# A change to a kernel

A Trainium2 kernel in raw Bass. Each change is traced through the code before it is run; then its result is given, and at the end why.

## The inputs

From the reference program:

~~~python
kernel_name = 'mk_gnn_preln_d4_gnn_r8_c5aa60'
~~~

The reference program's inputs, by name, type and shape:

~~~text
x: float32 [6250, 48]
src: int32 [206250]
dst: int32 [206250]
edge_attr_40: float32 [206250, 40]
edge_type_4: int32 [206250]
edge_type_8: int32 [206250]
edge_weight: float32 [206250]
edge_weight1: float32 [206250, 1]
node_type_119: int32 [6250]
node_vec: float32 [6250]
L0_gnn_W1: float32 [48, 40]
L0_gnn_b1: float32 [48]
L0_gnn_W2: float32 [48, 48]
L0_gnn_b2: float32 [48]
L0_gnn_emb: float32 [119, 32]
L0_gnn_adaptW: float32 [32, 32]
L0_gnn_gamma: float32 [48]
L0_gnn_beta: float32 [48]
L1_gnn_W: float32 [192, 48]
L1_gnn_b: float32 [48]
L2_gnn_weight1: float32 [8, 48, 48]
L2_gnn_weight2: float32 [8, 48, 48]
L2_gnn_bias1: float32 [48]
L2_gnn_bias2: float32 [48]
~~~

## The kernel

This version passes the check below. Parts that the changes do not touch are left out, as marked.

~~~python
import concourse.bass as bass
from concourse import mybir
from contextlib import ExitStack
import numpy as np
fp32 = mybir.dt.float32
bf16 = mybir.dt.bfloat16
i32 = mybir.dt.int32
ALU = mybir.AluOpType
ACT = mybir.ActivationFunctionType
AX = mybir.AxisListType
P = 128
N = 6250
H = 48
E = 206250
R = 40
G = 32
NTYPE = 119
NREL1, NREL2 = 4, 8
NT = -(-N // P)
NP = NT * P
T = 16
CH = T * P
NC = -(-E // CH)
EP = NC * CH
NE = NC * T
ITEMS = NC + NT - 1
# ... lines 27 to 35 left out
def allocate(nc, ctx):
    m = Memory()
    def sb(name, shape, dt=fp32):
        return ctx.enter_context(nc.sbuf_tensor(name, shape, dt))
# ... lines 40 to 49 left out
    m.acc = sb("acc", [P, NT, H + 2])
    m.emb = sb("emb_rows", [P, NT, 2 * G])
    m.mult = sb("mult", [P, NT])
    m.rdeg = sb("rdeg", [P, NT])
    m.iota = sb("iota", [P, P])
    m.node = sb("node", [P, NT])
# ... lines 56 to 59 left out
    m.sfirst = sb("sfirst", [1, NC], i32)
    m.slast = sb("slast", [1, NC], i32)
    m.dfirst = sb("dfirst", [1, NC], i32)
    m.dlast = sb("dlast", [1, NC], i32)
    m.stat = sb("stat", [P, 4, NT])
    m.square = sb("square", [P, H])
    m.zero = sb("zero_bf", [P, 512], bf16)
# ... lines 67 to 75 left out
    m.sp_turns, m.pool_turns, m.pe_turns, m.dve_turns = (
        ctx.enter_context(nc.semaphore(n)) for n in ("sp_turns", "pool_turns", "pe_turns", "dve_turns"))
# ... lines 78 to 92 left out
def over_steps(eng, total, ring, step):
# ... lines 94 to 96 left out
    with eng.Fori(1, rounds) as v:
        u = eng.snap(v, min_val=1, max_val=rounds - 1)
# ... lines 99 to 102 left out
def over_chunks(eng, chunk, ring=2):
    over_steps(eng, NC, ring, chunk)
def before(n, least):
    return isinstance(n, int) and n < least
def col(n):
    return bass.ds(n, 1) if not isinstance(n, int) else slice(n, n + 1)
def over_items(eng, k, first, last, c, item):
    at = bass.ds(c, 1) if not isinstance(c, int) else slice(c, c + 1)
    lo = eng.value_load(first[0:1, at], min_val=0, max_val=NT - 1)
    hi = eng.value_load(last[0:1, at], min_val=0, max_val=NT - 1)
    with eng.Fori(lo, hi + 1) as v:
        item(eng.snap(k, min_val=0, max_val=NC + NT), eng.snap(v, min_val=0, max_val=NT - 1))
        eng.reg_add(k, k, 1)
    return hi
def cols(c, n=T):
    return bass.ds(c * n, n) if not isinstance(c, int) else slice(c * n, (c + 1) * n)
class Chain:
    def __init__(self, eng, sem, base=0):
        self.eng, self.sem, self.base, self.n = eng, sem, base, 0
# ... lines 122 to 125 left out
def layer_norm(nc, dve, link, m, src, out, scratch, var_ready, std_ready, nth, gamma=None, beta=None):
# ... lines 127 to 129 left out
    link(nc.vector.tensor_scalar(mean, mean, -1.0 / H, None, ALU.mult))
    link(nc.vector.tensor_tensor(out, src, wide(mean), ALU.add))
    link(nc.vector.tensor_tensor(scratch, out, out, ALU.mult))
    link(nc.vector.reduce_sum(var, scratch, AX.X))
    nc.vector.tensor_scalar(var, var, 1.0 / H, EPS, ALU.mult, ALU.add).then_inc(var_ready, 1)
    dve.wait_ge(std_ready, nth)
    link(nc.vector.reciprocal(var, m.stat[:, 2, :]))
    link(nc.vector.tensor_tensor(out, out, wide(var), ALU.mult))
    if gamma is None:
        link(nc.vector.tensor_scalar(out, out, 0.0, None, ALU.max))
    else:
        feat = lambda a: a.unsqueeze(1).to_broadcast([P, NT, H])
        link(nc.vector.tensor_tensor(out, out, feat(gamma), ALU.mult))
        link(nc.vector.tensor_tensor(out, out, feat(beta), ALU.add))
def split(nc, link, hi, mid, lo, x, rest):
    link(nc.vector.tensor_copy(hi, x))
    link(nc.vector.tensor_tensor(rest, x, hi, ALU.subtract))
# ... lines 147 to 151 left out
def sort_buffers(nc, ctx, m, name):
# ... lines 153 to 163 left out
    sem = lambda n: ctx.enter_context(nc.semaphore(name + n))
    b.counted, b.summed, b.prod_ready, b.added = sem("counted"), sem("summed"), sem("prod_ready"), sem("added")
    return b
def sort_places(nc, dve, link, b, raw, bucket_raw, out):
# ... lines 168 to 170 left out
    for t in range(NT):
        link(nc.vector.tensor_scalar(b.mask, b.bucket, float(t), 0.0, ALU.is_equal, ALU.add,
                                     accum_out=b.count[:, t:t + 1]))
    nc.vector.engine_nop().then_inc(b.counted, 1)
    dve.wait_ge(b.summed, 1)
    link(nc.vector.tensor_copy(b.offset[:, :], b.before_ps[:, :]))
    link(nc.vector.tensor_tensor_scan(b.end[:, :], b.one[:, 0:NT], b.total_ps[:, :], 0.0, ALU.mult, ALU.add))
    link(nc.vector.tensor_tensor(b.offset[:, 1:NT], b.offset[:, 1:NT], b.end[:, 0:NT - 1], ALU.add))
    for t in range(NT):
        link(nc.vector.tensor_scalar(b.mask, b.bucket, float(t), None, ALU.is_equal))
        link(nc.vector.tensor_tensor_scan(b.scan, b.one, b.mask, b.offset[:, t:t + 1], ALU.mult, ALU.add))
        if t >= 2:
            dve.wait_ge(b.added, t)
        nc.vector.tensor_tensor(b.prod[t % 2], b.scan, b.mask, ALU.mult).then_inc(b.prod_ready, 1)
# ... lines 185 to 187 left out
def sort_adds(nc, pool, b):
    nc.gpsimd.memset(b.place, -1.0).then_inc(b.added, 1)
    for t in range(NT):
        pool.wait_ge(b.prod_ready, t + 1)
        pool.wait_ge(b.added, t + 1)
        nc.gpsimd.tensor_tensor(b.place, b.place, b.prod[t % 2], ALU.add).then_inc(b.added, 1)
# ... lines 194 to 199 left out
def load(nc, ctx, m, ins, dram):
    raw_src, raw_dst = raw_views(m)
    _, after, tile_a, tile_b, diff = carve(m, [NE], [NE], [NE], [NE], [NE])
    after = after.bitcast(i32)
# ... lines 204 to 207 left out
    sem = lambda n: ctx.enter_context(nc.semaphore(n))
    dst_in, rest_in, iotas, dchain, worst_ready, worst_row = (
        sem("dst_in"), sem("rest_in"), sem("iotas"), sem("load_chain"), sem("worst_ready"), sem("worst_row"))
    with nc.Block() as block:
# ... lines 212 to 220 left out
        def _(pool):
            nc.gpsimd.iota(icol[:, :], [[1, P]], 0, 0)
            nc.gpsimd.iota(inode[:, :], [[P, NT]], 0, 1)
            nc.gpsimd.iota(ibase[:, :], [[P, NT]], 0, 0).then_inc(iotas, 1)
        @block.vector
        def _(dve):
            link = Chain(dve, dchain)
            dve.wait_ge(iotas, 1)
            nc.vector.tensor_copy(m.iota[:, :], icol[:, :])
            nc.vector.tensor_copy(m.iota_bf[:, :], icol[:, :])
            nc.vector.tensor_copy(m.base[:, :], ibase[:, :])
            nc.vector.memset(m.zero[:, :], 0.0)
            nc.vector.memset(m.ones[:, :], 1.0)
            link(nc.vector.tensor_copy(m.node[:, :], inode[:, :]))
            number = m.node[:, 0:1]
            nc.vector.tensor_scalar(m.lower[:, :], m.iota[:, :], number, None, ALU.is_gt)
            nc.vector.tensor_scalar(m.ident_bf[:, :], m.iota_bf[:, :], number, None, ALU.is_equal)
            link(nc.vector.tensor_scalar(m.ident[:, :], m.iota[:, :], number, None, ALU.is_equal))
# ... lines 239 to 250 left out
def reorder(nc, ctx, m, ins, dram):
# ... lines 252 to 254 left out
    spot_all = m.acc[:, :, :].rearrange("p j f -> p (j f)")[:, 0:NE].bitcast(i32)
    spot = ctx.enter_context(nc.sbuf_tensor("spot", [P, T], i32))
    b = sort_buffers(nc, ctx, m, "r_")
    sem = lambda n: ctx.enter_context(nc.semaphore(n))
    dchain, attr_in, filled, scattered, fields_in, dst_out, placed = (
        sem("r_chain"), sem("r_attr"), sem("r_filled"), sem("r_scattered"), sem("r_fields"), sem("r_dst"), sem("r_placed"))
    buffer_free = sem("r_free")
    def flag(eng):
        return eng.value_load(m.unsorted[0:1, 0:1], min_val=0, max_val=1)
    with nc.Block() as block:
        @block.sync
        def _(sp):
            with sp.If(flag(sp)), nc.allow_non_contiguous_dma(reason="the general path"):
                sp.wait_ge(placed, 1)
                with sp.Fori(0, NC) as v:
                    c = sp.snap(v, min_val=0, max_val=NC - 1)
                    sp.wait_ge(buffer_free, c + 1)
                    sp.sem_inc(m.sp_turns, 1)
                    sp.dma_start(edge[:, :, 0:R], ins.attr.rearrange("(c p t) r -> p c t r", p=P, t=T)[:, col(c), :, :]
                                 .rearrange("p c t r -> p (c t) r")).then_inc(attr_in, 16)
                sp.wait_ge(buffer_free, NC + 1)
                with sp.Fori(0, NC) as v:
                    c = sp.snap(v, min_val=0, max_val=NC - 1)
# ... lines 278 to 282 left out
                sp.wait_ge(fields_in, 16 * NC * len(fields))
# ... lines 284 to 292 left out
        def _(dve):
            with dve.If(flag(dve)):
                link = Chain(dve, dchain)
                sort_places(nc, dve, link, b, raw_dst, spot_all, spot_all)
                nc.vector.engine_nop().then_inc(placed, 1)
                with dve.Fori(0, NC) as v:
                    c = dve.snap(v, min_val=0, max_val=NC - 1)
# ... lines 300 to 305 left out
        def _(pool):
            with pool.If(flag(pool)):
                sort_adds(nc, pool, b)
                pool.sem_inc(buffer_free, 1)
                with pool.Fori(0, NC) as v:
                    c = pool.snap(v, min_val=0, max_val=NC - 1)
                    pool.wait_ge(filled, c + 1)
                    pool.sem_inc(m.pool_turns, 1)
                    for t in range(T):
                        nc.gpsimd.indirect_dma_start(
                            out=dram.sorted, out_offset=bass.IndirectOffsetOnAxis(ap=spot[:, t:t + 1], axis=0),
                            in_=edge[:, t, :], in_offset=None).then_inc(scattered, 16)
                    pool.wait_ge(scattered, c * (16 * T) + 16 * T)
                    pool.sem_inc(buffer_free, 1)
def setup(nc, ctx, m, ins, dram):
# ... lines 321 to 325 left out
    edge0, tiles = sb("edge0", [1, NC]), sb("tiles", [1, NC])
    iitem, item, item_chunk = sb("iitem", [1, ITEMS], i32), sb("item", [1, ITEMS]), sb("item_chunk", [1, ITEMS])
    iedge = sb("iedge", [1, NC], i32)
    draw = sb("draw", [1, 2, NC], i32)
# ... lines 330 to 333 left out
    sem = lambda n: ctx.enter_context(nc.semaphore(n))
# ... lines 335 to 337 left out
    var_ready, std_ready, dchain, cut_ready, angle, item_ready, base_ready = (
        sem("var0"), sem("std0"), sem("setup_chain"), sem("cut_ready"), sem("angle"), sem("item_ready"), sem("base_ready"))
    wide48 = lambda a: a.unsqueeze(2).to_broadcast([P, NT, H])
    with nc.Block() as block:
        @block.sync
        def _(sp):
            with nc.allow_non_contiguous_dma(reason="small arrays, once"):
# ... lines 345 to 349 left out
                sp.dma_start(m.mult[:, :], ins.mult).then_inc(x_in, 16)
# ... lines 351 to 355 left out
        def _(pool):
            nc.gpsimd.iota(iedge[:, :], [[CH, NC]], 0, 0)
            nc.gpsimd.iota(iitem[:, :], [[1, ITEMS]], 0, 0).then_inc(iotas, 1)
# ... lines 359 to 361 left out
            for j in range(NT):
                nc.gpsimd.indirect_dma_start(
                    out=m.emb[:, j, :], out_offset=None, in_=dram.emb,
                    in_offset=bass.IndirectOffsetOnAxis(ap=ztype[:, j:j + 1], axis=0)).then_inc(emb_rows_in, 16)
        @block.tensor
        def _(pe):
# ... lines 368 to 371 left out
            nc.tensor.matmul(ps_base[:, :], m.ones[0:1, :], item[:, :], start=True, stop=True).then_inc(base_ready, 1)
# ... lines 373 to 378 left out
        def _(dve):
            link = Chain(dve, dchain)
# ... lines 381 to 384 left out
            link(nc.vector.scalar_tensor_tensor(m.row1[:, :], m.dstf[:, :], float(NREL1), m.row1[:, :], ALU.mult, ALU.add))
            link(nc.vector.scalar_tensor_tensor(m.row2[:, :], m.srcf[:, :], float(NREL2), m.row2[:, :], ALU.mult, ALU.add))
# ... lines 387 to 390 left out
            link(nc.vector.scalar_tensor_tensor(angles, m.w[:, :], -1.0, m.w[:, :], ALU.mult, ALU.max))
            link(nc.vector.tensor_scalar(angles, angles, CUTOFF, None, ALU.min))
            nc.vector.tensor_scalar(m.cut[:, :], angles, -float(np.pi) / CUTOFF, HALFPI,
                                    ALU.mult, ALU.add).then_inc(angle, 1)
            link(nc.vector.tensor_scalar(inside, m.w[:, :], CUTOFF, 0.5, ALU.is_lt, ALU.mult))
            dve.wait_ge(cut_ready, 1)
            link(nc.vector.scalar_tensor_tensor(m.cut[:, :], m.cut[:, :], 1.0, inside, ALU.add, ALU.mult))
            dve.wait_ge(iotas, 1)
            nc.vector.tensor_copy(item[:, :], iitem[:, :])
            link(nc.vector.tensor_copy(edge0[:, :], iedge[:, :]))
            grid = m.work[0:1, 0:NC * NT].rearrange("p (c b) -> p c b", b=NT)
            tile_end = b.end[0:1, :].unsqueeze(1).to_broadcast([1, NC, NT])
            for out in (m.sfirst, m.slast):
                if out is m.slast:
                    link(nc.vector.tensor_scalar(edge0[:, :], edge0[:, :], float(CH - 1), None, ALU.add))
                link(nc.vector.tensor_tensor(grid, tile_end, edge0[0:1, :].unsqueeze(2).to_broadcast([1, NC, NT]),
# ... lines 407 to 409 left out
            link(nc.vector.tensor_tensor(tiles[:, :], tiles[:, :], item[:, 0:NC], ALU.add))
            grid = m.work[0:1, 0:(ITEMS * NC + 1) // 2 * 1].bitcast(bf16)[:, 0:ITEMS * NC].rearrange("p (k c) -> p k c", c=NC)
            link(nc.vector.tensor_tensor(grid, tiles[0:1, :].unsqueeze(1).to_broadcast([1, ITEMS, NC]),
                                         item[0:1, :].unsqueeze(2).to_broadcast([1, ITEMS, NC]), ALU.is_lt))
            link(nc.vector.reduce_sum(item_chunk[:, :], grid, AX.X))
            link(nc.vector.tensor_copy(m.ichunk[:, :], item_chunk[:, :]))
            link(nc.vector.tensor_tensor(item[:, :], item[:, :], item_chunk[:, :], ALU.subtract))
            nc.vector.tensor_copy(m.itile[:, :], item[:, :]).then_inc(item_ready, 1)
            dve.wait_ge(base_ready, 1)
            link(nc.vector.tensor_scalar(m.ibase[:, :], ps_base[:, :], float(P), None, ALU.mult))
# ... lines 420 to 423 left out
            link(nc.vector.tensor_tensor(rows[:, :, 0:H], m.h[:, :, :], wide48(m.mult[:, :]), ALU.mult))
            dve.wait_ge(emb_rows_in, 16 * NT)
            link(nc.vector.tensor_copy(rows[:, :, H:H + G], m.emb[:, :, G:2 * G]))
            link(nc.vector.tensor_copy(rows[:, :, H + G], m.mult[:, :]))
# ... lines 428 to 432 left out
def layer0_edges(nc, ctx, m, ins, dram):
    attr, dr0, dr1, onehot, z, rec0, rec1 = carve(
        m, [4, 512], [CH], [CH], [CH // 2], [2, 512], [T, REC], [T, REC])
    onehot = onehot.bitcast(bf16)
# ... lines 437 to 441 left out
    pb = lambda n, s: ctx.enter_context(nc.psum_tensor(n, s, fp32))
# ... lines 443 to 445 left out
    sem = lambda n: ctx.enter_context(nc.semaphore(n))
# ... lines 447 to 450 left out
    onehot_ready, onehot_free, chunk_items = sem("onehot_ready"), sem("onehot_free"), sem("chunk_items")
# ... lines 452 to 455 left out
    with nc.Block() as block:
        @block.sync
        def _(sp):
# ... lines 459 to 463 left out
            def loads(dst_row, attributes):
                def chunk(c, u, s):
                    if not before(c, 2):
                        sp.wait_ge(chunk_items, c - 1)
                        sp.sem_inc(m.sp_turns, 1)
                    sp.dma_start(drow[s], dst_row.rearrange("(c e) -> c e", e=CH)[col(c), :]
                                 .to_broadcast([P, CH])).then_inc(drow_in[s], 16)
                    for g in range(4):
                        if not before(c, 1):
                            sp.wait_ge(z_ready, c * 4 + (g - 3))
                            sp.sem_inc(m.sp_turns, 1)
                        attributes(c, g)
                over_chunks(sp, chunk)
            unsorted = sp.value_load(m.unsorted[0:1, 0:1], min_val=0, max_val=1)
            def whole_quarter(c, g):
                sp.dma_start(attr[0:R, g, :], laid[:, col(c), g, :].rearrange("r c e -> r (c e)")).then_inc(attr_in[g], 16)
            def tile_by_tile(c, g):
# ... lines 481 to 484 left out
                sp.sem_inc(attr_in[g], 16)
# ... lines 486 to 490 left out
        def _(pe):
            pe.wait_ge(weights_in, 48)
            pe.wait_ge(ones_set, 1)
            pe.sem_inc(onehot_free, 2)
            with pe.register("k_edges") as k:
                pe.reg_mov(k, 0)
                def chunk(c, u, s):
                    def hidden(g):
                        pe.wait_ge(attr_in[g], c * 16 + 16)
                        pe.sem_inc(m.pe_turns, 1)
                        if not (before(c, 1) and g < 2):
                            pe.wait_ge(silu_done, c * 4 + (g - 1))
                            pe.sem_inc(m.pe_turns, 1)
                        nc.tensor.matmul(z_ps[0:H, g % 2, :], w1T[:, :], attr[0:R, g, :],
                                         start=True, stop=True).then_inc(z_ready, 1)
                    def gates(g):
# ... lines 507 to 509 left out
                        for t in range(4):
                            last = nc.tensor.matmul(gate_ps[:, 4 * g + t, 0:H], z[0:H + 1, g % 2, t * P:(t + 1) * P],
                                                    w2T[:, :], start=True, stop=True)
                        if g == 3:
                            last.then_inc(gate_ready, 1)
# ... lines 515 to 521 left out
                    for b in range(4):
                        nc.tensor.matmul(rows_ps[:, 4 * b:4 * b + 4, :].rearrange("p t f -> p (t f)"),
                                         m.zero[:, 0:P], m.zero[:, :], start=True, stop=False)
                    def item(k, j):
                        for half in (0, 1):
                            pe.wait_ge(onehot_ready, k * 2 + (half + 1))
                            for t in range(half * T // 2, (half + 1) * T // 2):
                                for a in range(3):
                                    last = nc.tensor.matmul(
                                        rows_ps[:, t, 0:TW], onehot[:, t * P:(t + 1) * P],
                                        m.t0[:, col(j), a, 0:TW].rearrange("p j f -> p (j f)"), start=False, stop=False)
                            last.then_inc(onehot_free, 1)
                    over_items(pe, k, m.dfirst, m.dlast, c, item)
                    for b in range(4):
                        last = nc.tensor.matmul(rows_ps[:, 4 * b:4 * b + 4, :].rearrange("p t f -> p (t f)"),
                                                m.zero[:, 0:P], m.zero[:, :], start=False, stop=True)
                    last.then_inc(rows_ready, 1)
# ... lines 539 to 553 left out
        def _(dve):
            nc.vector.memset(z[0:64, :, :], 1.0).then_inc(ones_set, 1)
            with dve.register("k_edges") as k:
                dve.reg_mov(k, 0)
                def chunk(c, u, s):
                    dve.wait_ge(drow_in[s], u * 16 + 16)
                    def item(k, j):
                        for half in (0, 1):
                            part = slice(half * CH // 2, (half + 1) * CH // 2)
                            dve.wait_ge(onehot_free, k * 2 + (half + 1))
                            nc.vector.tensor_scalar(onehot[:, part], drow[s][:, part], m.node[:, col(j)], None,
                                                    ALU.is_equal).then_inc(onehot_ready, 1)
                    over_items(dve, k, m.dfirst, m.dlast, c, item)
# ... lines 567 to 573 left out
                    nc.vector.tensor_tensor(rec[s][:, :, H:2 * H], rows_ps[:, :, 0:H],
                                            m.cut[:, cols(c)].unsqueeze(2).to_broadcast([P, T, H]),
                                            ALU.mult).then_inc(rows_scaled, 1)
                    dve.wait_ge(gate_ready, c + 1)
                    dve.wait_ge(rows_scaled, c + 1)
                    nc.vector.tensor_tensor(rec[s][:, :, 0:H], gate_ps[:, :, 0:H], rec[s][:, :, H:2 * H],
                                            ALU.mult).then_inc(rec_ready, 1)
                over_chunks(dve, chunk)
        @block.gpsimd
        def _(pool):
            def chunk(c, u, s):
                pool.wait_ge(rec_ready, c + 1)
                pool.wait_ge(rows_copied, c + 1)
                pool.sem_inc(m.pool_turns, 1)
                for t in range(T):
                    nc.gpsimd.indirect_dma_start(
                        out=dram.rec, out_offset=bass.IndirectOffsetOnAxis(ap=place[s][:, t:t + 1], axis=0),
                        in_=rec[s][:, t, :], in_offset=None).then_inc(scattered[s], 16)
            over_chunks(pool, chunk)
            pool.wait_ge(scattered[0], 16 * T * ((NC + 1) // 2))
            pool.wait_ge(scattered[1], 16 * T * (NC // 2))
def layer0_sums(nc, ctx, m, dram):
    PART = H + 2
# ... lines 597 to 600 left out
    rec, onehot, onehotT = (r0, r1, r2, r3), [tiles(a) for a in (o0, o1, o2, o3)], [tiles(a) for a in (t0, t1)]
# ... lines 602 to 606 left out
    local, adapt, total = sb("local", [P, 2, T]), sb("adapt", [P, 2, T]), sb("total", [P, PART])
    pb = lambda n, s, d=fp32: ctx.enter_context(nc.psum_tensor(n, s, d))
    tr_ps, emb_ps, sum_ps = pb("tr_ps", [P, 2, T, P], bf16), pb("emb_ps", [P, 2, T, G]), pb("sum_ps", [P, 2, 512])
    sem = lambda n: ctx.enter_context(nc.semaphore(n))
    rec_in = [sem(f"rec_in{i}") for i in range(4)]
    ones_set, local_ready, onehot_ready, tr_ready, tr_copied, kept, emb_ready = (
        sem("c_ones"), sem("c_local"), sem("c_onehot"), sem("c_tr"), sem("c_copied"), sem("c_kept"), sem("c_emb"))
    prod_ready, adapt_ready, scaled_ready, msg_ready, sum_ready, total_ready, acc_done = (
        sem("c_prod"), sem("c_adapt"), sem("c_scaled"), sem("c_msg"), sem("c_sum"), sem("c_total"), sem("c_acc"))
    hi_ready, rest_ready, mid_ready, lo_ready = sem("c_hi"), sem("c_rest"), sem("c_mid"), sem("c_lo")
    RING = 4
    HALF = (slice(0, T // 2), slice(T // 2, T))
    with nc.Block() as block:
        @block.sync
        def _(sp):
            def item(k, u, s):
                c = sp.value_load(m.ichunk[0:1, col(k)], min_val=0, max_val=NC - 1)
                if not before(k, 4):
                    sp.wait_ge(msg_ready, k * 2 - 6)
                    sp.sem_inc(m.sp_turns, 1)
                    sp.wait_ge(kept, k * 3 - 9)
                    sp.sem_inc(m.sp_turns, 1)
                sp.dma_start(rec[s % RING].rearrange("p t f -> p (t f)"),
                             dram.rec.rearrange("(c p t) f -> p c (t f)", p=P, t=T)[:, col(c), :]
                             .rearrange("p c f -> p (c f)")).then_inc(rec_in[s % RING], 16)
            over_steps(sp, ITEMS, RING, item)
        def arrived(eng, k, u, s):
            eng.wait_ge(rec_in[s % RING], u * 16 + 16)
        @block.vector
        def _(dve):
# ... lines 637 to 639 left out
            nc.vector.memset(m.acc[:, :, :], 0.0).then_inc(acc_done, 1)
            nc.vector.engine_nop().then_inc(ones_set, 1)
            def build(k, u, s):
                arrived(dve, k, u, s)
                nc.vector.tensor_scalar(local[:, s % 2, :], rec[s % RING][:, :, SRC], m.ibase[:, col(k)], None,
                                        ALU.subtract).then_inc(local_ready, 1)
                dve.wait_ge(local_ready, k + 1)
                if not before(k, 4):
                    dve.wait_ge(sum_ready, k - 3)
                for g in (0, 1):
                    nc.vector.tensor_tensor(onehot[s % RING][:, HALF[g], :],
                                            m.iota_bf[:, :].unsqueeze(1).to_broadcast([P, T // 2, P]),
                                            local[:, s % 2, HALF[g]].unsqueeze(2).to_broadcast([P, T // 2, P]),
                                            ALU.is_equal).then_inc(onehot_ready, 1)
            def adapted(k, s):
                r = rec[s % RING]
# ... lines 656 to 658 left out
                nc.vector.tensor_tensor(prod[s % 2], emb_ps[:, s % 2, :, :], r[:, :, 2 * H:2 * H + G],
                                        ALU.mult).then_inc(prod_ready, 1)
# ... lines 661 to 666 left out
            def add_up(k, s, j):
                dve.wait_ge(sum_ready, k + 1)
                dve.wait_ge(acc_done, k + 1)
                nc.vector.reduce_sum(total[:, :], sum_ps[:, s % 2, 0:3 * PART].rearrange("p (a f) -> p f a", f=PART),
                                     AX.X).then_inc(total_ready, 1)
                dve.wait_ge(total_ready, k + 1)
                acc = m.acc[:, col(j), :].rearrange("p j f -> p (j f)")
                nc.vector.tensor_tensor(acc, acc, total[:, :], ALU.add).then_inc(acc_done, 1)
            def item_tile(k):
                return dve.value_load(m.itile[0:1, col(k)], min_val=0, max_val=NT - 1)
            def item(k, u, s):
# ... lines 678 to 684 left out
                if not before(k, 3):
                    add_up(k - 3, s + 1, j)
            over_steps(dve, ITEMS, RING, item)
            end = ITEMS % RING
# ... lines 689 to 691 left out
            for k in (3, 2, 1):
                add_up(ITEMS - k, end + 4 - k, item_tile(ITEMS - k))
        @block.gpsimd
        def _(pool):
            pool.wait_ge(ones_set, 1)
            def message(k, s):
                r = rec[s % RING]
# ... lines 699 to 701 left out
                nc.gpsimd.tensor_tensor(scaled[s % 2], r[:, :, H:2 * H],
                                        adapt[:, s % 2, :].unsqueeze(2).to_broadcast([P, T, H]),
                                        ALU.mult).then_inc(scaled_ready, 1)
                nc.gpsimd.tensor_copy(msg[s % 2][:, :, H], r[:, :, 2 * H + G]).then_inc(msg_ready, 1)
                pool.wait_ge(scaled_ready, k + 1)
                nc.gpsimd.tensor_tensor(msg[s % 2][:, :, 0:H], scaled[s % 2], r[:, :, 0:H],
                                        ALU.add).then_inc(msg_ready, 1)
# ... lines 709 to 714 left out
            def item(k, u, s):
# ... lines 716 to 718 left out
            over_steps(pool, ITEMS, RING, item)
            rest_of(ITEMS - 1, ITEMS % RING + 3)
        @block.scalar
        def _(act):
            act.wait_ge(ones_set, 1)
            def high_part(k, s):
                act.wait_ge(msg_ready, k * 2 + 2)
                if not before(k, 2):
                    act.wait_ge(sum_ready, k - 1)
# ... lines 728 to 731 left out
            def item(k, u, s):
                c = act.value_load(m.ichunk[0:1, col(k)], min_val=0, max_val=NC - 1)
# ... lines 734 to 736 left out
                for to, field in ((s_src, SRC), (s_row1, ROW1), (s_w, WEIGHT)):
                    nc.scalar.copy(to[:, cols(c)], rec[s % RING][:, :, field]).then_inc(kept, 1)
# ... lines 739 to 746 left out
                    high_part(k - 1, s + 3)
            over_steps(act, ITEMS, RING, item)
            end = ITEMS % RING
            middle_part(ITEMS - 2, end + 2)
            high_part(ITEMS - 1, end + 3)
            middle_part(ITEMS - 1, end + 3)
        @block.tensor
        def _(pe):
            def sums(k, s):
                pe.wait_ge(lo_ready, k + 1)
                if not before(k, 2):
                    pe.wait_ge(acc_done, k)
                for t in range(T):
                    last = nc.tensor.matmul(sum_ps[:, s % 2, 0:3 * PART], onehot[s % RING][:, t, :],
                                            parts[s % 2][:, t, :, :].rearrange("p a f -> p (a f)"),
                                            start=(t == 0), stop=(t == T - 1))
                last.then_inc(sum_ready, 1)
            def item(k, u, s):
                if not before(k, 3):
                    sums(k - 3, s + 1)
                for g in (0, 1):
                    pe.wait_ge(onehot_ready, k * 2 + (g + 1))
                    if not before(k, 2):
                        pe.wait_ge(tr_copied, k * 2 + (g - 3))
                    for t in range(T)[HALF[g]]:
                        last = nc.tensor.transpose(tr_ps[:, s % 2, t, :], onehot[s % RING][:, t, :], m.ident_bf[:, :])
                    last.then_inc(tr_ready, 1)
                j = pe.value_load(m.itile[0:1, col(k)], min_val=0, max_val=NT - 1)
                if not before(k, 2):
                    pe.wait_ge(prod_ready, k - 1)
                for g in (0, 1):
                    pe.wait_ge(tr_copied, k * 2 + (g + 1))
                    for t in range(T)[HALF[g]]:
                        for a in range(3):
                            last = nc.tensor.matmul(emb_ps[:, s % 2, t, :], onehotT[s % 2][:, t, :],
                                                    m.emb3[:, col(j), a * G:(a + 1) * G].rearrange("p j f -> p (j f)"),
                                                    start=(a == 0), stop=(a == 2))
                last.then_inc(emb_ready, 1)
            over_steps(pe, ITEMS, RING, item)
            for k in (3, 2, 1):
                sums(ITEMS - k, ITEMS % RING + 4 - k)
RING = 4
def tile_of(a, j):
    return a[:, col(j), :].rearrange("p j f -> p (j f)")
def finished_tiles(eng, done, last, step):
    lo = eng.snap(done, min_val=0, max_val=NT - 1)
    with eng.If(lo < last):
        with eng.Fori(lo, last) as v:
            step(eng.snap(v, min_val=0, max_val=NT - 2))
        eng.reg_mov(done, last)
def tile_norm(nc, dve, link, m, j, h, var_ready, std_ready):
    x, square = tile_of(m.x, j), m.square[:, :]
    mean, var, std = (m.stat[:, i, col(j)] for i in (0, 1, 2))
    link(nc.vector.reduce_sum(mean, x, AX.X))
    link(nc.vector.tensor_scalar(mean, mean, -1.0 / H, None, ALU.mult))
    link(nc.vector.tensor_scalar(h, x, mean, None, ALU.add))
    link(nc.vector.tensor_tensor(square, h, h, ALU.mult))
    link(nc.vector.reduce_sum(var, square, AX.X))
    nc.vector.tensor_scalar(var, var, 1.0 / H, EPS, ALU.mult, ALU.add).then_inc(var_ready, 1)
    dve.wait_ge(std_ready, j + 1)
    link(nc.vector.reciprocal(var, std))
    return nc.vector.tensor_scalar(h, h, var, 0.0, ALU.mult, ALU.max)
def tile_root(nc, act, m, j, var_ready, std_ready):
    act.wait_ge(var_ready, j + 1)
    nc.scalar.activation(m.stat[:, 2, col(j)], m.stat[:, 1, col(j)], ACT.Sqrt).then_inc(std_ready, 1)
def gather_sums(nc, ctx, m, name, table, rows, weight, key, first, last_tile, nodes):
    *got, onehot, rest = carve(m, *[[T, H]] * RING, [T, P], [WORK - RING * T * H - T * P])
    node = nodes(nc, ctx, m, rest)
    sb = lambda n, s, d=fp32: ctx.enter_context(nc.sbuf_tensor(name + n, s, d))
    row = [sb(f"row{i}", [P, T], i32) for i in range(RING)]
    local = sb("local", [P, T])
# ... lines 818 to 825 stand in the diff
        def _(sp):
            node.sync(sp)
        @block.scalar
        def _(act):
            node.scalar_begins(act)
            done = ctx.enter_context(act.register(name + "act_done"))
            act.reg_mov(done, 0)
            def finished(c):
                last = act.value_load(last_tile[0:1, col(c)], min_val=0, max_val=NT - 1)
                finished_tiles(act, done, last, lambda j: node.scalar(act, j))
            def chunk(c, u, s):
                if not before(u, 1):
                    act.wait_ge(gathered[s], u * (16 * T))
                nc.scalar.copy(row[s][:, :], rows[:, cols(c)]).then_inc(row_ready, 1)
                if not before(c, RING):
                    finished(c - RING)
            over_chunks(act, chunk, RING)
            for c in range(NC - RING, NC):
                finished(c)
            node.scalar(act, NT - 1)
        @block.gpsimd
        def _(pool):
# ... lines 848 to 854 stand in the diff
                        out=got[s][:, t, :], out_offset=None, in_=table,
                        in_offset=bass.IndirectOffsetOnAxis(ap=row[s][:, t:t + 1], axis=0)).then_inc(gathered[s], 16)
            over_chunks(pool, chunk, RING)
        @block.vector
# ... lines 859 to 867 stand in the diff
                    dve.wait_ge(gathered[s], u * (16 * T) + 16 * T)
                    dve.sem_inc(m.dve_turns, 1)
                    def item(k, j):
# ... lines 871 to 912 stand in the diff
assert NG * GN == NT
def node_layer1(nc, ctx, m, ins, dram):
    scratch, hT, y = carve(m, [NT, H], [GN, P], [GN, NREL1 * H])
    sb = lambda n, s, d=fp32: ctx.enter_context(nc.sbuf_tensor(n, s, d))
    gamma, beta, w = sb("gamma", [P, H]), sb("beta", [P, H]), sb("w_rel", [H, NREL1 * H])
    pb = lambda n, s: ctx.enter_context(nc.psum_tensor(n, s, fp32))
    hT_ps, y_ps = pb("hT_ps", [P, 8, P]), pb("y_ps", [P, 8, 256])
    sem = lambda n: ctx.enter_context(nc.semaphore(n))
    in_sem, var_ready, std_ready, dchain, h_ready = sem("n1_in"), sem("n1_var"), sem("n1_std"), sem("n1_chain"), sem("n1_h")
    tr_ready, tr_copied, y_ready, y_copied, y_out = sem("n1_tr"), sem("n1_trc"), sem("n1_y"), sem("n1_yc"), sem("n1_out")
    wide = lambda a: a.unsqueeze(2).to_broadcast([P, NT, H])
    with nc.Block() as block:
        @block.sync
        def _(sp):
            sp.dma_start(gamma[:, :], ins.gamma.to_broadcast([P, H])).then_inc(in_sem, 16)
            sp.dma_start(beta[:, :], ins.beta.to_broadcast([P, H])).then_inc(in_sem, 16)
            sp.dma_start(w[:, :].rearrange("i (r o) -> i r o", o=H), ins.W.rearrange("(r i) o -> i r o", i=H)).then_inc(in_sem, 16)
            for q in range(NG):
                sp.wait_ge(y_copied, q + 1)
                sp.dma_start(dram.tab1.rearrange("(j p r) f -> p j (r f)", p=P, r=NREL1)[:, q * GN:(q + 1) * GN, :],
                             y).then_inc(y_out, 16)
            sp.wait_ge(y_out, 16 * NG)
        @block.scalar
        def _(act):
            for n in (1, 2, 3):
                square_root(nc, act, m, var_ready, std_ready, n)
        @block.vector
        def _(dve):
            link = Chain(dve, dchain)
            total, count = m.stat[:, 3, :], m.stat[:, 1, :]
            dve.wait_ge(in_sem, 48)
            link(nc.vector.tensor_scalar(total, m.acc[:, :, H], 1e-8, None, ALU.max))
            link(nc.vector.reciprocal(total, total))
            link(nc.vector.tensor_tensor(m.acc[:, :, 0:H], m.acc[:, :, 0:H], wide(total), ALU.mult))
            link(nc.vector.tensor_tensor(m.acc[:, :, 0:H], m.acc[:, :, 0:H], m.h[:, :, :], ALU.add))
            layer_norm(nc, dve, link, m, m.acc[:, :, 0:H], m.h[:, :, :], scratch, var_ready, std_ready, 1,
                       gamma[:, :], beta[:, :])
            link(nc.vector.tensor_tensor(m.x[:, :, :], m.x[:, :, :], m.h[:, :, :], ALU.add))
            nc.vector.tensor_scalar(count, m.acc[:, :, H + 1], 1.0, None, ALU.max).then_inc(var_ready, 1)
            dve.wait_ge(std_ready, 2)
            link(nc.vector.reciprocal(m.rdeg[:, :], m.stat[:, 2, :]))
            layer_norm(nc, dve, link, m, m.x[:, :, :], m.h[:, :, :], scratch, var_ready, std_ready, 3)
            nc.vector.engine_nop().then_inc(h_ready, 1)
            for q in range(NG):
                dve.wait_ge(tr_ready, q + 1)
                nc.vector.tensor_copy(hT[0:H, :, :], hT_ps[0:H, 0:GN, :]).then_inc(tr_copied, 1)
                dve.wait_ge(y_ready, q + 1)
                if q:
                    dve.wait_ge(y_out, 16 * q)
                nc.vector.tensor_copy(y, y_ps[:, 0:GN, 0:NREL1 * H]).then_inc(y_copied, 1)
        @block.tensor
        def _(pe):
            pe.wait_ge(h_ready, 1)
            for q in range(NG):
                for t in range(GN):
                    last = nc.tensor.transpose(hT_ps[0:H, t, :], m.h[:, q * GN + t, :], m.ident[:, :])
                last.then_inc(tr_ready, 1)
                pe.wait_ge(tr_copied, q + 1)
                if q:
                    pe.wait_ge(y_copied, q)
                for t in range(GN):
                    last = nc.tensor.matmul(y_ps[:, t, 0:NREL1 * H], hT[0:H, t, :], w[:, :], start=True, stop=True)
                last.then_inc(y_ready, 1)
class Node:
    tensor = None
def layer2_table(ins, dram):
    def nodes(nc, ctx, m, work):
        NPAIR = NREL2 // 2
        hT, mid, y = work[:, 0:P], work[:, P:5 * P], work[:, 5 * P:5 * P + NREL2 * H]
        h = work[:, 5 * P + NREL2 * H:5 * P + NREL2 * H + H]
        sb = lambda n, s, d=fp32: ctx.enter_context(nc.sbuf_tensor(n, s, d))
        bias = sb("n2_bias", [P, H])
        wa, wb, ba = sb("wa", [H, NREL2 * H]), sb("wb", [2 * H, NPAIR, 2 * H]), sb("ba", [2 * H, 1])
        pb = lambda n: ctx.enter_context(nc.psum_tensor(n, [P, 512], fp32))
        hT_ps, mid_ps, y_ps = pb("n2_hT_ps"), pb("mid_ps"), pb("n2_y_ps")
        sem = lambda n: ctx.enter_context(nc.semaphore(n))
        in_sem, z_ready, var_ready, std_ready, dchain, h_ready = (
# ... lines 990 to 993 left out
        node = Node()
        def sync(sp):
# ... lines 996 to 1002 left out
            with sp.Fori(0, NT) as v:
                j = sp.snap(v, min_val=0, max_val=NT - 1)
                sp.wait_ge(y_moved, j + 2)
                sp.sem_inc(m.sp_turns, 1)
                sp.dma_start(tile_of(dram.tab2.rearrange("(j p r) f -> p j (r f)", p=P, r=NREL2), j), y).then_inc(y_free, 16)
            sp.wait_ge(y_free, 16 * NT + 16)
        def scalar_begins(act):
            act.wait_ge(in_sem, 80)
            act.sem_inc(tr_copied, 1)
            act.sem_inc(y_moved, 1)
# ... lines 1013 to 1025 left out
        def vector(dve, j):
            link = Chain(dve, dchain, j * 8)
            link(nc.vector.tensor_tensor(tile_of(m.x, j), tile_of(m.x, j), tile_of(m.acc[:, :, 0:H], j), ALU.add))
            link(nc.vector.tensor_tensor(tile_of(m.x, j), tile_of(m.x, j), bias[:, :], ALU.add))
            dve.wait_ge(tr_copied, j + 1)
            tile_norm(nc, dve, link, m, j, h, var_ready, std_ready).then_inc(h_ready, 1)
            assert link.n == 8
        def tensor_begins(pe):
            pe.wait_ge(in_sem, 80)
        def tensor(pe, j):
            pe.wait_ge(h_ready, j + 1)
            pe.sem_inc(m.pe_turns, 1)
            nc.tensor.transpose(hT_ps[0:H, 0:P], h, m.ident[:, :]).then_inc(tr_ready, 1)
            pe.wait_ge(tr_copied, j + 2)
            for r in range(NPAIR):
                last = nc.tensor.matmul(mid_ps[0:2 * H, r * P:(r + 1) * P], wa[:, 2 * H * r:2 * H * (r + 1)], hT[0:H, :],
                                        start=True, stop=True)
            last.then_inc(mid_ready, 1)
            pe.wait_ge(mid_done, j + 1)
            pe.wait_ge(y_moved, j + 1)
            for r in range(NPAIR):
                last = nc.tensor.matmul(y_ps[:, 2 * H * r:2 * H * (r + 1)], mid[0:2 * H, r * P:(r + 1) * P], wb[:, r, :],
                                        start=True, stop=True)
            last.then_inc(y_ready, 1)
        node.sync, node.scalar_begins, node.scalar = sync, scalar_begins, scalar
        node.vector_begins, node.vector, node.tensor_begins, node.tensor = vector_begins, vector, tensor_begins, tensor
        return node
    return nodes
def layer3_table(ins, dram):
    def nodes(nc, ctx, m, work):
        bias = ctx.enter_context(nc.sbuf_tensor("n3_bias", [P, H], fp32))
        sem = lambda n: ctx.enter_context(nc.semaphore(n))
        in_sem, var_ready, std_ready, dchain, tab_out, h_ready = (
            sem("n3_in"), sem("n3_var"), sem("n3_std"), sem("n3_chain"), sem("n3_out"), sem("n3_h"))
        node = Node()
        def sync(sp):
            sp.dma_start(bias[:, :], ins.bias2.to_broadcast([P, H])).then_inc(in_sem, 16)
            with sp.Fori(0, NT) as v:
                j = sp.snap(v, min_val=0, max_val=NT - 1)
                sp.wait_ge(h_ready, j + 1)
                sp.sem_inc(m.sp_turns, 1)
                sp.dma_start(tile_of(dram.tab3.rearrange("(j p) f -> p j f", p=P), j), tile_of(m.h, j)).then_inc(tab_out, 16)
# ... lines 1068 to 1074 left out
        def vector(dve, j):
            link = Chain(dve, dchain, j * 10)
            sums = tile_of(m.acc[:, :, 0:H], j)
            link(nc.vector.tensor_tensor(sums, sums, bias[:, :], ALU.add))
            link(nc.vector.tensor_scalar(sums, sums, 0.0, None, ALU.max))
            link(nc.vector.tensor_tensor(tile_of(m.x, j), tile_of(m.x, j), sums, ALU.add))
            link(tile_norm(nc, dve, link, m, j, tile_of(m.h, j), var_ready, std_ready))
            assert link.n == 10
            nc.vector.tensor_scalar(tile_of(m.h, j), tile_of(m.h, j), m.rdeg[:, col(j)], None, ALU.mult).then_inc(h_ready, 1)
        node.sync, node.scalar_begins, node.scalar = sync, scalar_begins, scalar
        node.vector_begins, node.vector = vector_begins, vector
        return node
    return nodes
def result(out):
    def nodes(nc, ctx, m, work):
        sem = lambda n: ctx.enter_context(nc.semaphore(n))
        dchain, x_ready, stored = sem("f_chain"), sem("f_ready"), sem("stored")
        node = Node()
        def sync(sp):
            with sp.Fori(0, NT) as v:
                j = sp.snap(v, min_val=0, max_val=NT - 1)
                sp.wait_ge(x_ready, j + 1)
                sp.sem_inc(m.sp_turns, 1)
                sp.dma_start(tile_of(out.rearrange("(j p) f -> p j f", p=P), j), tile_of(m.x, j)).then_inc(stored, 16)
# ... lines 1099 to 1101 left out
        def vector(dve, j):
            link = Chain(dve, dchain, j)
            sums = tile_of(m.acc[:, :, 0:H], j)
            link(nc.vector.tensor_scalar(sums, sums, m.rdeg[:, col(j)], None, ALU.mult))
            nc.vector.tensor_tensor(tile_of(m.x, j), tile_of(m.x, j), sums, ALU.add).then_inc(x_ready, 1)
        node.sync, node.scalar_begins, node.scalar, node.vector_begins, node.vector = (
            sync, nothing, nothing, nothing, vector)
        return node
    return nodes
def gnn(nc, ins, out):
# ... lines 1112 to 1115 left out
    dram.rec = nc.dram_tensor("records", [EP, REC], fp32).ap()
# ... lines 1117 to 1140 left out
def kernel(x, src, dst, edge_attr_40, edge_type_4, edge_type_8, edge_weight, edge_weight1, node_type_119, node_vec,
# ... lines 1142 to 1152 left out
    def by_chunk(a):
        return a.reshape(NC, P, T).transpose(1, 0, 2).reshape(P, NE)
# ... lines 1155 to 1158 left out
    laid = {
        "x": padded(x, NP), "src": by_chunk(padded(src, EP, N)), "dst": dst_natural[:EP].reshape(NC, P, T).transpose(0, 2, 1).reshape(EP),
        "dst_laid": by_chunk(dst_natural[:EP]), "dst_after": by_chunk(dst_natural[1:]),
        "attr": attr, "attrT": attr.reshape(NC, P, T, R).transpose(3, 0, 2, 1).reshape(R, EP),
        "type4": by_chunk(padded(edge_type_4, EP)), "type8": by_chunk(padded(edge_type_8, EP)),
        "w": by_chunk(padded(edge_weight, EP)), "w1": by_chunk(padded(_np.asarray(edge_weight1).reshape(-1), EP)),
        "ztype": by_tile(padded(node_type_119, NP)), "mult": by_tile(padded(node_vec, NP)),
# ... lines 1166 to 1183 left out
~~~

## The check

Each version is built for the chip and then run in the instruction-level simulator with its race detector on. The run must end, and the outputs must be finite and agree with the reference within bounds. A version can fail by a data race, a semaphore race, a deadlock, NaN or inf, wrong values, a read of memory that it has not written, or a refusal by the build. The simulator fills memory that was never written with NaN and refuses most reads of bytes that still belong to an earlier tile.

## Change 1, to the kernel above

~~~diff
--- before.py
+++ after.py
@@ -818,8 +818,8 @@
     sum_ps = ctx.enter_context(nc.psum_tensor(name + "sum_ps", [P, H], fp32))
     sem = lambda n: ctx.enter_context(nc.semaphore(name + n))
     gathered = [sem(f"gathered{i}") for i in range(RING)]
-    row_ready, got_used, onehot_ready, sum_ready, acc_done, dchain, weight_ready = (
-        sem("row_ready"), sem("got_used"), sem("onehot"), sem("sum"), sem("acc"), sem("chain"), sem("weight_ready"))
+    row_ready, got_used, onehot_ready, onehot_free, acc_done, dchain, weight_ready = (
+        sem("row_ready"), sem("got_used"), sem("onehot"), sem("free"), sem("acc"), sem("chain"), sem("weight_ready"))
     now = sb("now", [P, 2, T])
     with nc.Block() as block:
         @block.sync
@@ -848,7 +848,7 @@
             def chunk(c, u, s):
                 pool.wait_ge(row_ready, c + 1)
                 if not before(c, RING):
-                    pool.wait_ge(got_used, c - (RING - 1))
+                    pool.wait_ge(got_used, c - (RING - 2))
                 pool.sem_inc(m.pool_turns, 1)
                 for t in range(T):
                     nc.gpsimd.indirect_dma_start(
@@ -859,9 +859,16 @@
         def _(dve):
             nc.vector.memset(m.acc[:, :, :], 0.0).then_inc(acc_done, 1)
             node.vector_begins(dve)
-            with dve.register(name + "k") as k, dve.register(name + "dve_done") as done:
-                dve.reg_mov(k, 0)
-                dve.reg_mov(done, 0)
+            with (dve.register(name + "k") as k, dve.register(name + "dve_done") as done,
+                  dve.register(name + "dve_last") as last, dve.register(name + "dve_tile") as tile):
+                for r in (k, done, last, tile):
+                    dve.reg_mov(r, 0)
+                def add_up(k):
+                    j = dve.snap(tile, min_val=0, max_val=NT - 1)
+                    dve.wait_ge(onehot_free, k * 4 + 4)
+                    dve.wait_ge(acc_done, k + 1)
+                    acc = tile_of(m.acc[:, :, 0:H], j)
+                    nc.vector.tensor_tensor(acc, acc, sum_ps[:, :], ALU.add).then_inc(acc_done, 1)
                 def chunk(c, u, s):
                     nc.vector.tensor_copy(now[:, s % 2, :], weight[:, cols(c)]).then_inc(weight_ready, 1)
                     dve.wait_ge(weight_ready, c + 1)
@@ -871,42 +878,55 @@
                         nc.vector.tensor_scalar(local[:, :], key[:, cols(c)], m.base[:, bass.ds(j, 1)], None,
                                                 ALU.subtract).then_inc(dchain, 1)
                         dve.wait_ge(dchain, k + 1)
-                        for t in range(T):
-                            last = nc.vector.tensor_scalar(onehot[:, t, :], m.iota[:, :], local[:, t:t + 1],
-                                                           now[:, s % 2, t:t + 1], ALU.is_equal, ALU.mult)
-                            if t % 4 == 3:
-                                last.then_inc(onehot_ready, 1)
-                        dve.wait_ge(sum_ready, k + 1)
-                        dve.wait_ge(acc_done, k + 1)
-                        acc = m.acc[:, bass.ds(j, 1), 0:H].rearrange("p j f -> p (j f)")
-                        nc.vector.tensor_tensor(acc, acc, sum_ps[:, :], ALU.add).then_inc(acc_done, 1)
-                    last = over_items(dve, k, first, last_tile, c, item)
-                    nc.vector.engine_nop().then_inc(got_used, 1)
+                        for g in range(4):
+                            if g == 3:
+                                add_up(k)
+                            dve.wait_ge(onehot_free, k * 4 + (g + 1))
+                            for t in range(g * T // 4, (g + 1) * T // 4):
+                                last = nc.vector.tensor_scalar(onehot[:, t, :], m.iota[:, :], local[:, t:t + 1],
+                                                               now[:, s % 2, t:t + 1], ALU.is_equal, ALU.mult)
+                            last.then_inc(onehot_ready, 1)
+                        dve.wait_ge(onehot_ready, k * 4 + 4)
+                        dve.sem_inc(m.dve_turns, 1)
+                        dve.reg_mov(tile, j)
+                    hi = over_items(dve, k, first, last_tile, c, item)
                     dve.wait_ge(acc_done, dve.snap(k, min_val=1, max_val=NC + NT) + 1)
                     dve.sem_inc(m.dve_turns, 1)
-                    finished_tiles(dve, done, last, lambda j: node.vector(dve, j))
+                    nc.vector.engine_nop().then_inc(got_used, 1)
+                    finished_tiles(dve, done, dve.snap(last, min_val=0, max_val=NT - 1), lambda j: node.vector(dve, j))
+                    dve.reg_mov(last, hi)
                 over_chunks(dve, chunk, RING)
+                add_up(dve.snap(k, min_val=1, max_val=NC + NT))
+                dve.wait_ge(acc_done, dve.snap(k, min_val=1, max_val=NC + NT) + 2)
+                dve.sem_inc(m.dve_turns, 1)
+                finished_tiles(dve, done, dve.snap(last, min_val=0, max_val=NT - 1), lambda j: node.vector(dve, j))
                 node.vector(dve, NT - 1)
         @block.tensor
         def _(pe):
             if node.tensor:
                 node.tensor_begins(pe)
-            with pe.register(name + "k") as k, pe.register(name + "pe_done") as done:
-                pe.reg_mov(k, 0)
-                pe.reg_mov(done, 0)
+            nc.tensor.matmul(sum_ps[:, :], m.zero[:, 0:P], m.zero[:, 0:H], start=True, stop=True).then_inc(onehot_free, 1)
+            pe.sem_inc(onehot_free, 3)
+            with (pe.register(name + "k") as k, pe.register(name + "pe_done") as done,
+                  pe.register(name + "pe_last") as last):
+                for r in (k, done, last):
+                    pe.reg_mov(r, 0)
                 def chunk(c, u, s):
                     def item(k, j):
-                        for t in range(T):
-                            if t % 4 == 0:
-                                pe.wait_ge(onehot_ready, k * 4 + (t // 4 + 1))
-                            last = nc.tensor.matmul(sum_ps[:, :], onehot[:, t, :], got[s][:, t, :],
-                                                    start=(t == 0), stop=(t == T - 1))
-                        last.then_inc(sum_ready, 1)
-                    last = over_items(pe, k, first, last_tile, c, item)
+                        pe.wait_ge(acc_done, k + 2)
+                        for g in range(4):
+                            pe.wait_ge(onehot_ready, k * 4 + (g + 1))
+                            for t in range(g * T // 4, (g + 1) * T // 4):
+                                mm = nc.tensor.matmul(sum_ps[:, :], onehot[:, t, :], got[s][:, t, :],
+                                                      start=(t == 0), stop=(t == T - 1))
+                            mm.then_inc(onehot_free, 1)
+                    hi = over_items(pe, k, first, last_tile, c, item)
                     if node.tensor:
-                        finished_tiles(pe, done, last, lambda j: node.tensor(pe, j))
+                        finished_tiles(pe, done, pe.snap(last, min_val=0, max_val=NT - 1), lambda j: node.tensor(pe, j))
+                        pe.reg_mov(last, hi)
                 over_chunks(pe, chunk, RING)
                 if node.tensor:
+                    finished_tiles(pe, done, pe.snap(last, min_val=0, max_val=NT - 1), lambda j: node.tensor(pe, j))
                     node.tensor(pe, NT - 1)
 GN = 7
 NG = NT // GN
~~~

### Trace

1. Hunks in order.
 - Semaphores: `sum_ready` is dropped and `onehot_free` is added.
 - Pool: the `got_used` threshold goes from `c - 3` to `c - 2` (RING = 4).
 - Vector head: registers `last` and `tile` are added, with a helper `add_up` that reads `sum_ps` and adds it into a tile of `m.acc`.
 - Vector item: one-hots are built in four groups gated by `onehot_free`. The sum of the previous item is added before group 3. `got_used` moves after an `acc_done` wait, and `finished_tiles` uses the bound of the previous chunk. A drain follows the loop.
 - Tensor: an opening zero matmul into `sum_ps`, `sem_inc(onehot_free, 3)`, an `acc_done` gate, an increment per group, and delayed `finished_tiles`.

2. Names. Is any wait on `sum_ready` left? The removed `dve.wait_ge(sum_ready, k + 1)` and `last.then_inc(sum_ready, 1)` go together, and no other printed line of `gather_sums` uses it. In the vector item, `last = nc.vector.tensor_scalar(...)` is local to `item`, so it does not disturb the register `last` that `chunk` closes over. `chunk` itself now assigns `hi`. The tensor item uses `mm`. All four vector registers are set to 0 by the `reg_mov` loop before use.

3. Counts of `onehot_free`. The opening gives 1 + 3 = 4, and each item adds 4.
 - Item 0: the vector waits are 1, 2, 3, then 4 in `add_up(0)`, then 4.
 - Item 1: the waits are 5, 6, 7, 8. Value 5 means that group 0 of item 0 has been consumed.
 - Middle, item 60: group 0 waits for 241 = 4 + 4·59 + 1, so group 0 of item 59 has been consumed.
 - Each group write therefore follows the matmuls that read the same quarter of `onehot`. The semaphore is on the matmul itself, and the Trainium skill's TensorE page says matmuls complete in program order, so the last matmul of a group stands for its four.

4. Counts of `acc_done`. The memset gives 1 and each `add_up` gives 1. `add_up(k)` waits for `k + 1`: 1 for item 0, 2 for item 1. Before it there have been k adds, so this is met exactly when the prior add has finished. The tensor item waits `k + 2`: item 0 waits for 2, which is the add of the zero sum; item 1 waits for 3, which is the add of item 0's sum. Only then does `start=(t == 0)` overwrite `sum_ps`. In turn `add_up(1)` waits `onehot_free` 8, which is all four groups of item 0. PSUM reads and writes of this bank alternate.

5. Is the first read of `sum_ps` written? `nc.tensor.matmul(sum_ps[:, :], m.zero[:, 0:P], m.zero[:, 0:H], start=True, stop=True)` fills [128, 48] with zeros. `m.zero` is [P, 512] bf16, memset in the block of `load`. The wait for 4 cannot be met by the 3 alone, so `add_up(0)` needs the matmul too. It adds zero to tile 0, after the memset of `m.acc`.

6. Can the first waits be met by different increments? The page on PSUM says a sequencer instruction does not wait for an earlier engine instruction to complete. So `pe.sem_inc(onehot_free, 3)` may land before the matmul's 1, and the waits for 1, 2 and 3 of item 0 could be met by the 3 alone; the waits for 2 and 3 need it in any case. Those three waits protect nothing: no matmul has yet read `onehot`. The wait at 4 needs the total. Later increments follow it, because item 0 on the tensor side waits `acc_done` 2. The data are therefore ordered. Whether the detector objects to the value order of two increments from one engine cannot be read from the printed lines; this remains the weak place.

7. Cyclic wait? Vector item k, groups 0 to 2, needs tensor item k-1. That one needs `acc_done` k+1, given by `add_up(k-1)` in vector item k-1, and all four groups of item k-1, which the vector side has already issued. Tensor item k needs `add_up(k)`, which stands before group 3 in vector item k and needs only tensor item k-1. No ring of waits forms.

8. Scratch reuse on the vector engine. `local` and `now` are pointer operands of the one-hot instructions. The removed wait on `sum_ready` used to order their rewrite. `dve.wait_ge(onehot_ready, k * 4 + 4)` now ends each item, so every one-hot instruction has completed before `local` is rewritten in the next item or `now` in a later chunk.

9. `got` reuse. At the end of chunk c with k items in all, `add_up(k-1)` has waited `onehot_free` 4k, so items up to k-2 are consumed. Each chunk has at least one item, since the loop runs `lo` to `hi + 1`. So `got_used` = c+1 proves that chunk c-1 is consumed, but not chunk c. Pool chunk 4 overwrites the slot of chunk 0 and waits for 2, which proves chunk 0. Chunk 50 overwrites chunk 46 and waits for 48, reported by chunk 47, which proves 46. The old `c - 3` would have been one short; `c - 2` closes it. Vector chunk c-3 never needs the gathers of chunk c, so this does not block.

10. The delayed tile. `add_up` snaps `tile` before `dve.reg_mov(tile, j)` of the same item, so it uses the tile of the item before: 0 for item 0, the tile of item 0 for item 1. Across chunks the register persists.

11. Finished tiles. At the end of chunk c the wait `acc_done >= k + 1` covers adds through item k-2, hence all of chunk c-1. `finished_tiles` runs to `last`, the `hi` of chunk c-1, so every tile below it is complete. For chunk 0 `last` is 0 and `lo < last` is false. The pending add goes to a tile not below `hi` of chunk c-1, so `node.vector`, which for layer 3 rewrites `sums` in place, touches other tiles. `got_used` is issued before `finished_tiles`, so the node work does not hold the gathers.

12. Drain. With K items, `add_up(K)` waits `onehot_free` 4K+4, exactly the total, and `acc_done` K+1, exactly the prior count. The result is K+2, waited before the last `finished_tiles`. Then `node.vector(dve, NT - 1)` follows as before. Tensor and vector sides visit the same tiles in the same order.

13. Node hand-shake. Vector tile j waits `tr_copied`, which needs `node.tensor(j-1)`. The tensor engine reaches its own `finished_tiles` after items of chunk c, whose groups and `add_up` are already issued by the vector side. ScalarE runs `finished(c - RING)` after the row copy of chunk c, so it serves tiles below `hi` of chunk c-1 at its chunk c+3, whose preceding wait is only for gathers of chunk c-1. `finished(c-4)` there needs vector chunk c-3, whose rows were copied earlier. No ring closes. The scalar node bodies are left out.

14. Operands. `add_up` has one PSUM input on VectorE; the zero matmul output is 192 bytes per partition. Both are legal. The three extra registers are small; the register limit is not printed.

15. Weighing. No data fault, count mismatch or cycle was found. The riskiest new access is the reuse of `got`, closed by `pool.wait_ge(got_used, c - (RING - 2))`; the single `sum_ps` is closed by `pe.wait_ge(acc_done, k + 2)`. The remaining doubt is the opening pair of increments on `onehot_free`, which would show as a semaphore race. The forecast is a pass.

Verdict before the run: it passes the check (chance of passing: 78 in 100).

### Result

The version failed with a semaphore race.

~~~text
SemaphoreRace: DVE (I-7472) waits for semaphore $214 l1_free >= 1, which can be met by PE (I-9241) (incremented it to 1) and also by PE (I-9242) (incremented it to 4): on hardware the wait may pass after either.
~~~

## Trying a fix

Step 6 already names it: `$214 l1_free` is `onehot_free`; I-9241 is the opening matmul, to 1, and I-9242 is `pe.sem_inc(onehot_free, 3)`, to 4. Either meets the group 0 wait. The tensor engine must wait for the matmul's 1 before adding 3.

~~~diff
--- before.py
+++ after.py
@@ -907,4 +907,5 @@
                 node.tensor_begins(pe)
             nc.tensor.matmul(sum_ps[:, :], m.zero[:, 0:P], m.zero[:, 0:H], start=True, stop=True).then_inc(onehot_free, 1)
+            pe.wait_ge(onehot_free, 1)
             pe.sem_inc(onehot_free, 3)
             with (pe.register(name + "k") as k, pe.register(name + "pe_done") as done,
~~~

The 3 now follows the matmul's 1, which the vector wait for 1 counts, so it is safe even if it arrives before that wait. Waits for 2, 3 and 4 need both increments, and item 0 adds more only after `acc_done` 2. The total stays 4, and the new wait needs only the matmul. The risk is a second fault that this early stop hid, in the delayed add or the `got` reuse. Chance of passing: 85 in 100.

The patched version passed the check.

The run confirms that ordering the 3 after the matmul's 1 removes the race, and no further fault shows, so the delayed add and the `got` reuse pass here; the patched version was not run on a chip. The patch cures the fault. It keeps the overlap between items that the change made. Groups 0 to 2 of item 0 now also wait for the opening matmul, while item 0's matmuls already waited for `acc_done` 2, which needs both opening increments. No other printed place needs mending.

## Why change 1 failed

For a wait for at least a count, an increment that it did not count is safe when ordered after the wait or after the increments that it counted; ordered after neither, it races when the wait can also be met by it in place of one that was counted. That is how the race check judges a wait. Before the change this hand-shake was not primed: the vector engine ended each item with `dve.wait_ge(sum_ready, k + 1)`, and `sum_ready` had one source, the item's last matmul.

On a chip this ambiguity would likely do no harm (not run). The early waits, for 1, 2 and 3, guard `onehot`, which no matmul of this block has yet read. `add_up(0)` waits for 4, which needs both increments, before it reads `sum_ps`. The repair therefore makes the hand-shake unambiguous without changing a data order that was at risk.

The trace in hindsight. Step 6 went wrong in its close. It found the exact pair, then left the matter as unreadable: "Whether the detector objects to the value order of two increments from one engine cannot be read from the printed lines". The check lists a semaphore race among its failures, apart from a data race, and the step's own facts fit that whether or not data are harmed. Step 15 then ranked data safety above it and forecast a pass.

Being on one engine gave no order: one increment is attached to a matmul, the other is made by the sequencer. The same form, `pe.sem_inc(onehot_free, 2)` in `layer0_edges`, is safe because no engine increment of that semaphore precedes it, and the first later one follows `pe.wait_ge(onehot_ready, k * 2 + (half + 1))`. The counts in steps 3, 4, 9 and 12 hold on recount, and the patched version passed with them unchanged.

To carry over. When two increments of one semaphore have no order between them, as with an engine-attached increment followed by a bare `sem_inc`, check whether a wait can be met by either one; under this check that alone is a failure, even where no data depend on it.
